# A change to a kernel

A Trainium2 kernel in raw Bass. Each change is traced through the code before it is run; then its result is given, and at the end why.

## The inputs

From the reference program:

~~~python
kernel_name = 'mk_perceiver_d1_seqx_r4_cb2d18'
~~~

The reference program's inputs, by name, type and shape:

~~~text
x: float32 [32, 64, 256]
ctx_1024: float32 [32, 1601, 256]
mask_BxS2_bk0: bool [32, 1601]
L0_xattn_ln_x_g: float32 [256]
L0_xattn_ln_x_b: float32 [256]
L0_xattn_ln_l_g: float32 [256]
L0_xattn_ln_l_b: float32 [256]
L0_xattn_q_gamma: float32 [64]
L0_xattn_k_gamma: float32 [64]
L0_xattn_W_q: float32 [256, 256]
L0_xattn_W_kv: float32 [256, 512]
L0_xattn_W_out: float32 [256, 256]
L0_xattn_b_out: float32 [256]
L0_attn_emb_weight: float32 [32, 16]
L0_attn_qkv_w: float32 [3072, 256]
L0_attn_o_w: float32 [256, 1024]
L0_ffn_w1_w: float32 [1024, 256]
L0_ffn_w1_s: float32 [1024]
L0_ffn_w2_w: float32 [1024, 256]
L0_ffn_w2_s: float32 [1024]
L0_ffn_h1_w: float32 [1024, 1024]
L0_ffn_h1_s: float32 [1024]
L0_ffn_h2_w: float32 [1024, 1024]
L0_ffn_h2_s: float32 [1024]
L0_ffn_w3_w: float32 [256, 1024]
L0_ffn_w3_s: float32 [256]
~~~

## The kernel

This version passes the check below. Parts that the changes do not touch are left out, as marked.

~~~python
from collections import namedtuple
from contextlib import ExitStack
import numpy as np
import concourse.bass as bass
from concourse import mybir
F32 = mybir.dt.float32
BF16 = mybir.dt.bfloat16
I32 = mybir.dt.int32
U8 = mybir.dt.uint8
ALU = mybir.AluOpType
ACT = mybir.ActivationFunctionType
AX = mybir.AxisListType
ds = bass.ds
P = 128
B, S, D = 32, 64, 256
SC = 1601
FC = D // P
ROWS = B * S
RT = ROWS // P
# ... lines 20 to 23 left out
NT = B * KT
EC = 4
ER = NT // EC
# ... lines 27 to 33 left out
HID = 1024
HC = HID // P
BLK = 512
NB = ROWS // BLK
BR = BLK // P
# ... lines 39 to 41 left out
FFW = 2 * FC * HID + 2 * HC * HID + HC * D
PIECE = FFW // RT
# ... lines 44 to 49 left out
def flat(ap):
    return ap.rearrange("p a b -> p (a b)")
def build(nc, t, out):
    ctx = ExitStack()
    with ctx:
        def sb(name, shape, dt):
            return ctx.enter_context(nc.sbuf_tensor(name, shape, dt))
        xres = sb("xres", [P, RT, D], F32)
# ... lines 58 to 68 left out
        neghalf = sb("neghalf", [P, RT * 8], F32)
# ... lines 70 to 78 left out
        hs = sb("hs", [P, 4, HC], F32)
        stats = sb("stats", [P, RT, 6], F32)
        mv = sb("mv", [P, RT, 2], F32)
        var_eps = sb("ve", [P, RT], F32)
        rstd = sb("rstd", [P, RT], F32)
# ... lines 84 to 91 left out
        d_rn = sb("d_rn", [P, D], F32)
        tmp = sb("tmp", [P, 40 * 256], F32)
        ps = [ctx.enter_context(nc.psum_tensor(f"ps{i}", [P, 512], F32)) for i in range(8)]
        def carve(area, at, words, dt=F32):
            assert at + words <= area.shape[1], (at, words)
            piece = area[:, at:at + words]
            return piece if dt == F32 else piece.bitcast(dt)
# ... lines 99 to 131 left out
        def by_turns(at, words, dt=F32):
# ... lines 133 to 158 left out
        cst, cmv, cve, crs = stats[:, 0:G, :], mv[:, 0:G, :], var_eps[:, 0:G], rstd[:, 0:G]
# ... lines 160 to 179 left out
        h1, h2 = ff_weights(2 * FC * HID, HC, HID), ff_weights((2 * FC + HC) * HID, HC, HID)
        w3 = ff_weights(2 * (FC + HC) * HID, HC, D)
# ... lines 182 to 188 left out
        spl = carve(tmp, 8704, 512, BF16).rearrange("p (c n) -> p c n", n=P)
        ath, atl = (area.rearrange("p (c n) -> p c n", n=P) for area in
                    (wo[:, :, :, :].rearrange("p l c n -> p (l c n)"), carve(big, FFW + PIECE, 512, BF16)))
        pT = carve(tmp, 9216, 1024, BF16).rearrange("p (l c n) -> p l c n", l=2, n=P)
        d_rh, d_rl = maskb[:, 0:D // 2].bitcast(BF16), carve(big, FFW + PIECE + 512, D // 2, BF16)
        hb = [carve(tmp, 4096, 4096, BF16).rearrange("p (l c n) -> p l c n", l=2, c=HC),
# ... lines 195 to 203 stand in the diff
        p_scr = nc.dram_tensor("p_scr", [RT, P, 2 * D], BF16, kind="Internal").ap()
        v_scr = nc.dram_tensor("v_scr", [RT, P, 2 * D], BF16, kind="Internal").ap()
        splits = [(st_qkv, wqkv), (wkg[:, :, 0:D], wkx), (wkg[:, :, D:2 * D], wvx), (st_wo, wo)]
        D_RUN = range(1, RT - 3, 2)
        RUN, LAST = range(6, RT - 2, 2), RT + 5
# ... lines 209 to 214 stand in the diff
                m_halves m_terms n_halves n_terms x1_n r_st r_ve r_rs r_n r_g r_hi r_lo r_t r_e
                a_qkv a_raw a_sq a_ss a_vhi a_vlo a_ms a_rr a_qkn a_gq a_hi a_lo a_t a_qp a_kt a_s a_p a_phi a_plo
                a_qst a_pst a_vst
                acc_zero b_ld0 b_ld1 b_qld b_st b_ve b_rs b_n b_hi b_lo b_lo2 b_t b_tl b_eh b_el b_k b_ksq b_klo
                b_ss b_ms b_rr b_s b_sn b_p b_ph b_pl b_pv b_acc
                c_ld0 c_ld1 c_zero c_sel c_sums c_csum c_uh c_ul c_ub c_ot c_step c_on c_oh c_ol c_t c_te c_o c_x
                f_ld f_hi f_lo f_max f_any f_count f_known
                d_qk d_qhi d_qlo d_v d_vhi d_vlo d_s d_sb d_stat d_sub d_ex d_pn d_phi d_plo
# ... lines 223 to 228 left out
        def _(sp):
# ... lines 230 to 232 left out
            sp.dma_start(xres[:, :, :], t["x"].rearrange("(t p) n -> p t n", p=P)).then_inc(q.x_in, 16)
# ... lines 234 to 241 left out
            def a_step(k, p):
                if runs(k, -1):
                    if not isinstance(k, int) or k > 0:
# ... lines 245 to 282 left out
            with sp.Fori(RUN.start, RUN.stop - 1, 2) as k:
# ... lines 284 to 290 left out
            count = sp.value_load(wn[0:1, 0:1], min_val=1, max_val=NT)
# ... lines 292 to 296 left out
            with sp.Fori(0, count, 2 * G) as w:
# ... lines 298 to 301 left out
            sp.wait_ge(q.b_lo, count + 2 * G)
            sp.wait_ge(q.b_lo2, count + 2 * G)
            sp.sem_inc(q.gate, 1)
            sp.wait_ge(q.b_klo, count + G)
            sp.wait_ge(q.b_ksq, count + G)
            sp.wait_ge(q.b_acc, count)
# ... lines 308 to 317 left out
            with sp.Fori(2, RT - 1, 2) as n:
# ... lines 319 to 322 left out
            with sp.Fori(0, RT) as k:
                sp.wait_ge(q.f_lo, k)
                sp.dma_start(wst, t["wff"][ds(k, 1)].rearrange("t p n -> p (t n)")).then_inc(q.f_ld, 16)
            with sp.Fori(0, RT - 1, 2) as n:
# ... lines 327 to 332 left out
        def _(po):
            po.memset(neghalf[:, :], -0.5).then_inc(q.const_set, 1)
# ... lines 335 to 340 left out
            po.tensor_tensor(gq, gq, gk, ALU.mult).then_inc(q.gains, 1)
            po.wait_ge(q.gains, 1)
            po.tensor_scalar(gq, gq, SCALE, None, ALU.mult).then_inc(q.gains, 1)
            po.wait_ge(q.const_set, 5)
            def rows_norm(k):
                po.wait_ge(q.r_ve, k + 2)
                po.tensor_tensor(rstd[:, :], var_eps[:, :], neghalf[:, 0:RT], ALU.pow).then_inc(q.r_rs, 1)
            rows_norm(-1)
            rows_norm(0)
            def a_step(k, p):
                if runs(k, 2):
                    po.wait_ge(q.a_ms, k - 1)
                    po.tensor_tensor(rr[:, ds(k * 8 - 16, 8)], ss[:, ds(k * 8 - 16, 8)], neghalf[:, 0:8],
                                     ALU.pow).then_inc(q.a_rr, 1)
                if runs(k, 5):
                    po.wait_ge(q.a_phi, k - 4)
                    po.tensor_tensor(pls[1 - p][:, 1], pl_a[1 - p], pls[1 - p][:, 0], ALU.subtract).then_inc(q.a_plo, 1)
                if runs(k, 2):
                    row = qkraw[p][:, 0:D].rearrange("p (h d) -> p h d", h=XH)
                    po.wait_ge(q.a_qkn, k - 1)
                    po.tensor_tensor(row, row, gq.rearrange("p (h d) -> p h d", h=1).broadcast_to([P, XH, DH]),
                                     ALU.mult).then_inc(q.a_gq, 1)
                if runs(k, -2):
                    po.wait_ge(q.r_hi, k + 3)
                    if not isinstance(k, int) or k >= 0:
                        po.wait_ge(q.r_t, k + 1)
                    po.tensor_tensor(a_rl[:, p], a_rn[:, p], a_rh[:, p], ALU.subtract).then_inc(q.r_lo, 1)
                if runs(k, 2):
                    po.wait_ge(q.a_hi, k - 1)
                    po.tensor_tensor(qklo[p], qkraw[p], qkhi[p], ALU.subtract).then_inc(q.a_lo, 1)
            for k in range(-2, RUN.start):
                a_step(k, k % 2)
            with po.Fori(RUN.start, RUN.stop - 1, 2) as k:
                for p in range(2):
                    a_step(k + p, p)
            def b_scale(w1):
                po.wait_ge(q.b_ms, w1)
                po.tensor_tensor(sm2[:, :], sm1[:, :], neghalf[:, 0:AH], ALU.pow).then_inc(q.b_rr, G)
            def b_deviations(w1):
                po.wait_ge(q.b_ve, w1)
                po.tensor_tensor(crs, cve, neghalf[:, 0:G], ALU.pow).then_inc(q.b_rs, G)
# ... lines 382 to 385 left out
            po.wait_ge(q.r_n, RT)
# ... lines 387 to 390 left out
            count = po.value_load(wn[0:1, 0:1], min_val=1, max_val=NT)
            def b_low(w1, h):
                half = slice(0, G // 2)
                po.wait_ge(q.b_hi, w1 - G // 2)
                po.tensor_tensor(flat(xcl[h][:, half]), flat(xt[h][:, half]), flat(xch[h][:, half]),
                                 ALU.subtract).then_inc(q.b_lo, G)
# ... lines 397 to 399 left out
            with po.Fori(0, count, 2 * G) as w:
# ... lines 401 to 405 left out
            with po.Fori(0, RT - 1, 2) as n:
                for j in range(2):
                    po.wait_ge(q.c_uh, n + (j + 1))
                    for c in range(FC):
                        po.tensor_tensor(c_ul[j][:, c], acc_heads(n + j, c), c_uh[j][:, c], ALU.subtract).then_inc(q.c_ul, 1)
                    if j == 0:
                        po.wait_ge(q.c_on, n)
                    po.tensor_tensor(c_ub[j].rearrange("p (h d) -> p h d", h=XH),
                                     bv[:, :].rearrange("p (h d) -> p h d", h=XH),
# ... lines 415 to 422 stand in the diff
                    po.wait_ge(q.f_hi, k + 1)
                    po.tensor_tensor(wff[:, 1, ds(k * PIECE, PIECE)], wst, wff[:, 0, ds(k * PIECE, PIECE)],
                                     ALU.subtract).then_inc(q.f_lo, 1)
            for k in range(-3, D_RUN.start):
# ... lines 427 to 443 stand in the diff
            for k, (full, parts) in enumerate(splits):
                if k == 1:
                    act.wait_ge(q.wkg, FC)
                act.activation(parts[:, 0], full, ACT.Copy).then_inc(q.split_hi, 1)
            act.wait_ge(q.small_in, 16 * 8)
            act.activation(bo[:, 0, :], bof[:, :], ACT.Copy).then_inc(q.bo_hi, 1)
            def a_step(k, p):
                loop = not isinstance(k, int)
# ... lines 452 to 456 left out
                if runs(k, 4):
# ... lines 458 to 460 left out
                    act.activation(klt[p], ps[6][:, :].rearrange("p (k n) -> p k n", k=4), ACT.Copy).then_inc(q.a_kt, 1)
                if runs(k, 0):
# ... lines 463 to 465 left out
                    act.activation(aT[p].rearrange("p l c n -> p (l c n)"), ps[7][:, :].bitcast(BF16)[:, 0:4 * P],
                                   ACT.Copy).then_inc(q.r_e, 1)
                if runs(k, 0):
                    act.wait_ge(w_ld[p], 8 * k + (16 - 8 * p))
                    act.activation(wat[:, 0, ds(k * ATP, ATP)], st_at[p], ACT.Copy).then_inc(q.w_hi, 1)
                if runs(k, 5):
# ... lines 472 to 474 left out
                    act.activation(pls[1 - p][:, 0], pl_a[1 - p], ACT.Copy).then_inc(q.a_phi, 1)
                if runs(k, -2):
                    act.wait_ge(q.r_n, k + 3)
                    if loop or k >= 0:
                        act.wait_ge(q.r_t, k + 1)
                    act.activation(a_rh[:, p], a_rn[:, p], ACT.Copy).then_inc(q.r_hi, 1)
                if runs(k, 2):
# ... lines 482 to 484 left out
                    act.activation(qkhi[p], qkraw[p], ACT.Copy).then_inc(q.a_hi, 1)
                if runs(k, 1):
# ... lines 487 to 492 left out
                    act.activation(vst[1 - p][:, 0], ps[2 * (1 - p) + 1][:, 0:D], ACT.Copy).then_inc(q.a_vhi, 1)
            for k in range(-2, RUN.start):
                a_step(k, k % 2)
            with act.Fori(RUN.start, RUN.stop - 1, 2) as k:
                for p in range(2):
                    a_step(k + p, p)
            def b_high(w1, h, k, used):
# ... lines 500 to 503 left out
                act.activation(flat(xch[h][:, half]), flat(xt[h][:, half]), ACT.Copy).then_inc(q.b_hi, G // 2)
# ... lines 505 to 515 left out
            count = act.value_load(wn[0:1, 0:1], min_val=1, max_val=NT)
            def b_tokens(w1):
                act.wait_ge(q.b_t, w1)
                act.activation(xct[:, 0].rearrange("p c n -> p (c n)"), ps[0][:, :].bitcast(BF16),
                               ACT.Copy).then_inc(q.b_eh, G)
# ... lines 521 to 526 left out
            def b_exp(w, columns):
# ... lines 528 to 532 left out
                act.activation(flat(prh), flat(pr), ACT.Copy).then_inc(q.b_ph, G)
            b_tokens(G)
            b_keys(G)
            with act.Fori(0, count, 2 * G) as w:
# ... lines 537 to 546 left out
            b_high(count + 2 * G, 1, 1, True)
            act.wait_ge(q.b_acc, count)
            act.wait_ge(q.b_lo, count + 2 * G)
            act.wait_ge(q.b_lo2, count + 2 * G)
            act.wait_ge(q.b_t, count + G)
            def c_high(n, j, first=False):
                if not first:
                    act.wait_ge(q.c_ot, n - 1)
                for c in range(FC):
                    last = act.activation(c_uh[j][:, c], acc_heads(n, c), ACT.Copy)
                last.then_inc(q.c_uh, 1)
            def c_out_high(n, j):
                act.wait_ge(q.c_on, n + 1)
                act.activation(c_oth[j], c_ot[j], ACT.Copy).then_inc(q.c_oh, 1)
            def c_transposed(n, j):
                act.wait_ge(q.c_t, n + 1)
                act.activation(c_otT[j].rearrange("p l c n -> p (l c n)"), ps[2 + j][:, :].bitcast(BF16)[:, 0:4 * P],
                               ACT.Copy).then_inc(q.c_te, 1)
# ... lines 565 to 567 left out
            with act.Fori(1, RT - 2, 2) as n:
# ... lines 569 to 575 left out
            def row_store(n, bank, at):
                act.wait_ge(q.r_t, at)
                act.activation(rowT[:, :, :, ds(n * P, P)],
                               ps[bank][:, :].bitcast(BF16)[:, 0:4 * P].rearrange("p (l c n) -> p l c n", l=2, c=FC),
                               ACT.Copy).then_inc(q.r_e, 1)
            def d_qk(n, c):
                act.wait_ge(q.d_qk, 4 * n + (c + 1))
                act.activation(qkh[:, 4 * c:4 * c + 4].rearrange("p c n -> p (c n)"), ps[QK_BANKS[c]][:, :], ACT.Copy,
                               scale=SCALE if c < 2 else 1.0).then_inc(q.d_qhi, 1)
            def d_step(k, p):
                if runs(k, 0):
                    for l, done in enumerate((q.d_peh, q.d_pel)):
# ... lines 588 to 594 stand in the diff
                if runs(k, 0):
                    act.wait_ge(q.f_ld, 16 * k + 16)
                    act.activation(wff[:, 0, ds(k * PIECE, PIECE)], wst, ACT.Copy).then_inc(q.f_hi, 1)
                if runs(k, -1):
                    for c in range(2):
                        act.wait_ge(q.d_v, 2 * k + (c + 3))
                        act.activation(vh[1 - p][:, c * 512:c * 512 + 512], ps[c][:, :], ACT.Copy).then_inc(q.d_vhi, 1)
                    act.wait_ge(q.d_sub, k + 2)
                    act.activation(flat(sc), flat(sc), ACT.Exp).then_inc(q.d_ex, 1)
                if runs(k, 0):
                    act.wait_ge(q.d_pv, k + 1)
                    for b in range(2):
                        act.activation(ath[:, :, b * S:b * S + S], ps[6 + b][:, :].rearrange("p (c n) -> p c n", c=AP_),
                                       ACT.Copy).then_inc(q.d_ahi, 1)
                if runs(k, -2):
                    d_qk(k + 2, 0)
                    d_qk(k + 2, 1)
                if runs(k, -1):
                    act.wait_ge(q.d_pn, k + 2)
                    act.activation(flat(sph), flat(sc), ACT.Copy).then_inc(q.d_phi, 1)
# ... lines 615 to 636 stand in the diff
                        act.wait_ge(q.e_hf, HC * n)
                    else:
                        act.wait_ge(q.e_hf, HC * n + (m - 1))
                    act.activation(sil[m % 2], ps[2 * (m % 2)][:, :], ACT.Silu,
# ... lines 641 to 646 stand in the diff
                        if m < 2 and layer == 0:
                            act.wait_ge(q.e_lo, HC * n + HC)
                        else:
# ... lines 650 to 655 stand in the diff
            def moments(st, to, var, sems, k, done, step=1):
                halves, terms = sems
                n = st.shape[1]
                dif, dev, spread = mt[:, 0, 0:n], mt[:, 1, 0:n], mt[:, 2, 0:n]
                v.tensor_tensor(to[:, :, 0], st[:, :, 1], st[:, :, 4], ALU.add).then_inc(halves, step)
                v.tensor_tensor(dif, st[:, :, 1], st[:, :, 4], ALU.subtract).then_inc(halves, step)
                v.tensor_tensor(dev, st[:, :, 2], st[:, :, 5], ALU.add).then_inc(halves, step)
                v.wait_ge(halves, 3 * k)
                v.tensor_scalar(to[:, :, 0], to[:, :, 0], 0.5, None, ALU.mult).then_inc(terms, step)
                v.scalar_tensor_tensor(spread, dif, 0.25, dif, ALU.mult, ALU.mult).then_inc(terms, step)
                v.tensor_scalar(dev, dev, 1.0 / D, LN_EPS, ALU.mult, ALU.add).then_inc(terms, step)
                v.wait_ge(terms, 3 * k)
                v.tensor_tensor(var, dev, spread, ALU.add).then_inc(done, step)
# ... lines 669 to 671 left out
            v.tensor_scalar(maskb[:, :], maskbf, 1.0, -MASKED, ALU.subtract, ALU.mult).then_inc(q.consts_bf, 1)
# ... lines 673 to 683 left out
            for c in range(EC):
                v.tensor_scalar(hot[:, c], iota, pos[:, c:c + 1], actf[:, c:c + 1],
                                ALU.is_equal, ALU.mult).then_inc(q.hot, 1)
# ... lines 687 to 691 left out
            v.tensor_scalar(row128, ps[7][0:1, 0:NT], float(P), None, ALU.mult).then_inc(q.list_sb, 1)
            v.wait_ge(q.list_sb, 3)
            v.scalar_tensor_tensor(wl[:, 1, 0:NT], batch, float(KT), tile1, ALU.mult, ALU.add).then_inc(q.list_sb, 1)
            v.scalar_tensor_tensor(wl[:, 2, 0:NT], batch, float(SC), row128, ALU.mult, ALU.add).then_inc(q.list_sb, 1)
            groups = wl[:, :, 0:NT].rearrange("o k (g i) -> o k g i", i=G)
            for i in range(G - 1, 0, -1):
                high = groups[:, 0, :, G - 1] if i == G - 1 else groups[:, 3, :, 0]
                v.scalar_tensor_tensor(groups[:, 3, :, 0], high, float(1 << BB), groups[:, 0, :, i - 1],
                                       ALU.mult, ALU.add).then_inc(q.list_sb, 1)
                v.wait_ge(q.list_sb, 5 + G - i)
            v.wait_ge(q.x_in, 16)
            def rows_stats(k, src):
                with v.Fori(0, RT - 3, 4) as n:
                    for j in range(4):
                        v.bn_stats(flat(stats[:, ds(n + j, 1), :]), flat(src[:, ds(n + j, 1), :])).then_inc(q.r_st, 1)
                v.wait_ge(q.r_st, (k + 2) * RT)
                moments(stats, mv, var_eps[:, :], rows_moments, k + 2, q.r_ve)
            rows_stats(-1, xres)
            v.wait_ge(q.small_in, 16 * 8)
            v.wait_ge(q.wstage_in, 16 * 2)
            for c in range(FC):
                v.tensor_scalar(wkg[:, c], st_qkv[:, c, D:3 * D], lnx[:, 0, c:c + 1], None, ALU.mult).then_inc(q.wkg, 1)
            for c in range(FC):
                v.tensor_scalar(lnx_b[:, c], onesb[:, :], lnx[:, 1, c:c + 1], None, ALU.mult).then_inc(q.wkg, 1)
            v.wait_ge(q.r_rs, 1)
            with v.Fori(0, RT - 3, 4) as n:
                for j in range(4):
                    v.tensor_scalar(flat(xn1[:, ds(n + j, 1), :]), flat(xres[:, ds(n + j, 1), :]), mv[:, ds(n + j, 1), 0],
                                    rstd[:, ds(n + j, 1)], ALU.subtract, ALU.mult).then_inc(q.x1_n, 1)
                v.wait_ge(q.x1_n, n + 4)
                for j in range(4):
                    v.bn_stats(flat(stats[:, ds(n + j, 1), :]), flat(xn1[:, ds(n + j, 1), :])).then_inc(q.r_st, 1)
            v.wait_ge(q.r_st, 2 * RT)
            moments(stats, mv, var_eps[:, :], rows_moments, 2, q.r_ve)
            for k, (full, parts) in enumerate(splits):
                v.wait_ge(q.split_hi, k + 1)
                v.tensor_tensor(parts[:, 1], full, parts[:, 0], ALU.subtract).then_inc(q.split_lo, 1)
            v.wait_ge(q.bo_hi, 1)
            v.tensor_tensor(bo[:, 1, :], bof[:, :], bo[:, 0, :], ALU.subtract).then_inc(q.bo_lo, 1)
# ... lines 731 to 740 left out
            def a_step(k, p):
                loop = not isinstance(k, int)
# ... lines 743 to 751 left out
                if runs(k, -2):
                    n = k + 2
                    if loop or k >= 0:
                        v.wait_ge(q.r_lo, k + 1)
                    v.scalar_tensor_tensor(a_rn[:, p], flat(xn1[:, ds(n, 1), :]), mv[:, ds(n, 1), 0], lng,
                                           ALU.subtract, ALU.mult).then_inc(q.r_g, 1)
                    v.wait_ge(q.r_g, k + 3)
                    v.scalar_tensor_tensor(a_rn[:, p], a_rn[:, p], rstd[:, ds(n, 1)], lnb,
                                           ALU.mult, ALU.add).then_inc(q.r_n, 1)
                if runs(k, 2):
                    row = qkraw[p].rearrange("p (h d) -> p h d", d=DH)
                    v.wait_ge(q.a_rr, k - 1)
                    v.tensor_tensor(row, row, rr[:, ds(k * 8 - 16, 8)].rearrange("p (h o) -> p h o", o=1)
                                    .broadcast_to([P, 8, DH]), ALU.mult).then_inc(q.a_qkn, 1)
                if runs(k, 0):
                    v.wait_ge(q.w_hi, k + 1)
                    v.tensor_tensor(wat[:, 1, ds(k * ATP, ATP)], st_at[p], wat[:, 0, ds(k * ATP, ATP)],
                                    ALU.subtract).then_inc(q.w_lo, 1)
                if runs(k, 1):
# ... lines 771 to 778 left out
                    v.tensor_tensor(vst[j][:, 1], ps[2 * j + 1][:, 0:D], vst[j][:, 0], ALU.subtract).then_inc(q.a_vlo, 1)
                    v.wait_ge(q.a_ss, k)
                    v.tensor_scalar(ss[:, ds(k * 8 - 8, 8)], ss[:, ds(k * 8 - 8, 8)], 1.0 / DH, RMS_FLOOR,
                                    ALU.mult, ALU.max).then_inc(q.a_ms, 1)
            v.wait_ge(q.r_rs, 2)
            for k in range(-2, RUN.start):
                a_step(k, k % 2)
            with v.Fori(RUN.start, RUN.stop - 1, 2) as k:
                for p in range(2):
                    a_step(k + p, p)
            def b_moments(w1, h):
# ... lines 790 to 793 left out
                moments(cst, cmv, cve, group_moments, w1, q.b_ve, G)
            def b_norm(w1, h):
                v.wait_ge(q.b_rs, w1)
                for i in range(G):
                    v.tensor_scalar(xt[h][:, i], xt[h][:, i], cmv[:, i, 0:1], crs[:, i:i + 1],
                                    ALU.subtract, ALU.mult).then_inc(q.b_n, 1)
# ... lines 800 to 805 left out
            count = v.value_load(wn[0:1, 0:1], min_val=1, max_val=NT)
# ... lines 807 to 809 left out
            def b_keys(w1, c):
                v.wait_ge(q.b_ksq, w1 - G // HP * (HP - 1 - c))
                v.scalar_tensor_tensor(kct[:, 1, c], ps[2 + c][:, :], bk[:, c:c + 1], kct[:, 0, c],
                                       ALU.add, ALU.subtract).then_inc(q.b_klo, G // HP)
            def b_mean_squares(w1):
                v.wait_ge(q.b_ss, w1)
                v.tensor_scalar(sm1[:, :], ps[6][:, 0:AH], 1.0 / DH, RMS_FLOOR, ALU.mult, ALU.max).then_inc(q.b_ms, G)
            def b_scores(w1):
                v.wait_ge(q.b_rr, w1)
                for k in range(2):
                    v.wait_ge(q.b_s, w1 - (1 - k) * G // 2)
                    v.tensor_tensor(pr[:, 2 * k:2 * k + 2].rearrange("p i (h n) -> p (i h) n", n=S),
                                    ps[5 + k][:, :].rearrange("p (k n) -> p k n", n=S),
                                    sm2[:, 8 * k:8 * k + 8].rearrange("p (k o) -> p k o", o=1).broadcast_to([P, 8, S]),
                                    ALU.mult).then_inc(q.b_sn, G // 2)
            def b_low_second(w1, h):
                half = slice(G // 2, G)
                v.wait_ge(q.b_hi, w1)
                v.tensor_tensor(flat(xcl[h][:, half]), flat(xt[h][:, half]), flat(xch[h][:, half]),
                                ALU.subtract).then_inc(q.b_lo2, G)
            def b_low(w):
                v.wait_ge(q.b_ph, w + G)
                v.tensor_tensor(flat(prl), flat(pr), flat(prh), ALU.subtract).then_inc(q.b_pl, G)
            def b_sum(w, i, batch):
# ... lines 834 to 836 left out
                v.tensor_tensor(flat(sums), flat(sums), ps[7 if i % 2 == 0 else 0][:, :], ALU.add)
                v.tensor_tensor(flat(ones), flat(ones), ps[4 if i % 2 == 0 else 1][:, 0:HP], ALU.add).then_inc(q.b_acc, 1)
# ... lines 839 to 845 left out
            with v.Fori(0, count, 2 * G) as w:
# ... lines 847 to 863 left out
            v.wait_ge(q.b_acc, count)
            for j in range(2):
                for b in range(2):
                    v.memset(c_pb[j][b * S:b * S + S, :, :, 1 - b, :].rearrange("p l h n -> p (l h) n"), 0.0
                             ).then_inc(q.c_zero, 1)
            v.wait_ge(q.c_sums, 1)
            v.tensor_copy(csum.rearrange("p t (k h) -> p h t k", h=2),
# ... lines 871 to 880 stand in the diff
                v.wait_ge(q.c_ub, n + 1)
                v.tensor_tensor(c_ot[j], ps[j][:, 0:D], c_ub[j], ALU.add).then_inc(q.c_step, 1)
                v.wait_ge(q.c_step, 3 * n + 2)
                v.reciprocal(sm2[:, 0:XH], sm1[:, 0:XH]).then_inc(q.c_step, 1)
                v.wait_ge(q.c_step, 3 * n + 3)
                heads_ = c_ot[j].rearrange("p (h d) -> p h d", h=XH)
                v.tensor_tensor(heads_, heads_, sm2[:, 0:XH].rearrange("p (h o) -> p h o", o=1)
                                .broadcast_to([P, XH, DH]), ALU.mult).then_inc(q.c_on, 1)
            def c_low(n, j):
                v.wait_ge(q.c_oh, n + 1)
                v.tensor_tensor(c_otl[j], c_ot[j], c_oth[j], ALU.subtract).then_inc(q.c_ol, 1)
            def c_residual(n, j):
                v.wait_ge(q.c_o, n + 1)
                v.tensor_tensor(flat(xres[:, ds(n, 1), :]), flat(xres[:, ds(n, 1), :]), ps[4 + j][:, 0:D],
# ... lines 895 to 899 left out
                c_low(j, j)
            with v.Fori(2, RT - 1, 2) as n:
                for j in range(2):
                    c_normalise(n + j, j)
                    c_residual(n + (j - 2), j)
# ... lines 905 to 911 stand in the diff
                                       SCALE if c < 2 else 1.0,
                                       qkh[:, 4 * c:4 * c + 4].rearrange("p c n -> p (c n)"),
                                       ALU.mult, ALU.subtract).then_inc(q.d_qlo, 1)
            def d_low_max(n):
                v.wait_ge(q.f_lo, n + 1)
                v.tensor_reduce(lowmax[:, ds(n, 1)], wff[:, 1, ds(n * PIECE, PIECE)], AX.X, ALU.max,
                                apply_absolute_value=True).then_inc(q.f_max, 1)
            def heads(values):
                return values[:, :].rearrange("p (k o) -> p k o", o=1).broadcast_to([P, AH, S])
            def d_out(n):
                v.wait_ge(q.d_o, n + 1)
                v.tensor_tensor(flat(xres[:, ds(n, 1), :]), flat(xres[:, ds(n, 1), :]), ps[5][:, 0:D],
# ... lines 924 to 936 stand in the diff
                        v.tensor_tensor(sc[:, 8 * c:8 * c + 8].rearrange("p (c b) n -> p c b n", b=2),
                                        ps[2 + c][:, :].rearrange("p (c b n) -> p c b n", c=4, b=2),
                                        bias[:, 4 * c:4 * c + 4, :].rearrange("p c (o n) -> p c o n", o=1)
                                        .broadcast_to([P, 4, 2, S]), ALU.add).then_inc(q.d_sb, 1)
                    v.wait_ge(q.d_sb, 2 * k + 4)
                    v.tensor_reduce(sm1[:, :], sc, AX.X, ALU.max).then_inc(q.d_stat, 1)
                    v.wait_ge(q.d_stat, 3 * k + 4)
                    v.tensor_tensor(sc, sc, heads(sm1), ALU.subtract).then_inc(q.d_sub, 1)
                    for c in range(2):
                        v.wait_ge(q.d_vhi, 2 * k + (c + 3))
                        v.tensor_tensor(vlo[1 - p][:, c * 512:c * 512 + 512], ps[c][:, :],
                                        vh[1 - p][:, c * 512:c * 512 + 512], ALU.subtract).then_inc(q.d_vlo, 1)
# ... lines 949 to 952 left out
                if runs(k, 0):
                    for b in range(2):
                        v.wait_ge(q.d_ahi, 2 * k + (b + 1))
                        v.tensor_tensor(atl[:, :, b * S:b * S + S], ps[6 + b][:, :].rearrange("p (c n) -> p c n", c=AP_),
                                        ath[:, :, b * S:b * S + S], ALU.subtract).then_inc(q.d_alo, 1)
                if runs(k, -1):
                    v.wait_ge(q.d_stat, 3 * k + 6)
                    v.tensor_tensor(sc, sc, heads(sm3), ALU.mult).then_inc(q.d_pn, 1)
# ... lines 961 to 963 left out
                if runs(k, -1):
                    v.wait_ge(q.d_phi, k + 2)
                    v.tensor_tensor(spl.rearrange("p c n -> p (c n)"), flat(sc), sph.rearrange("p c n -> p (c n)"),
                                    ALU.subtract).then_inc(q.d_plo, 1)
                if runs(k, -2):
                    d_qk(k + 2, 2)
                    d_qk(k + 2, 3)
                if runs(k, 0):
                    d_low_max(k)
            for k in range(-3, D_RUN.start):
                d_step(k, k % 2)
# ... lines 975 to 996 stand in the diff
                        v.wait_ge(q.e_glo, 2 * HC * n)
                    else:
                        v.wait_ge(q.e_lo, HC * n + (m - 1))
                    v.scalar_tensor_tensor(hf[m % 2], ps[2 * (m % 2) + 1][:, :], hs[:, 1, m:m + 1], sil[m % 2],
                                           ALU.mult, ALU.mult).then_inc(q.e_hf, 1)
# ... lines 1002 to 1012 stand in the diff
                    v.tensor_tensor(fo[r % 2][:, :], ps[6 + r % 2][:, 0:D], w3s[:, :], ALU.mult).then_inc(q.e_os, 1)
# ... lines 1014 to 1019 stand in the diff
                last, k = None, 0
                for left, right in pairs:
                    for l, r in passes:
                        last = pe.matmul(to, left(l), right(r), start=start and k == 0,
                                         stop=k == len(pairs) * len(passes) - 1)
# ... lines 1025 to 1065 left out
            def a_step(k, p):
                loop = not isinstance(k, int)
                if runs(k, 0):
                    pe.wait_ge(q.r_lo, k + 1)
                    if loop or k > 0:
                        pe.wait_ge(q.r_e, k)
# ... lines 1072 to 1077 left out
                if runs(k, 1):
                    j = 1 - p
                    pe.wait_ge(q.r_e, k)
# ... lines 1081 to 1117 left out
            with pe.Fori(RUN.start, RUN.stop - 1, 2) as k:
# ... lines 1119 to 1123 left out
            count = pe.value_load(wn[0:1, 0:1], min_val=1, max_val=NT)
# ... lines 1125 to 1187 left out
            with pe.Fori(0, count, 2 * G) as w:
# ... lines 1189 to 1196 left out
            pe.wait_ge(q.b_acc, count)
# ... lines 1198 to 1241 left out
            with pe.Fori(4, RT - 1, 2) as n:
# ... lines 1243 to 1250 left out
            def rows_transpose(bank, parts):
                for l, part in enumerate(parts):
                    for c in range(FC):
                        at = (l * FC + c) * P
                        last = pe.transpose(ps[bank][:, :].bitcast(BF16)[:, at:at + P], part[:, c * P:(c + 1) * P],
                                            ident[:, :])
                last.then_inc(q.r_t, 1)
# ... lines 1258 to 1281 left out
            def d_step(k, p):
                loop = not isinstance(k, int)
# ... lines 1284 to 1288 left out
                            pe.wait_ge(q.d_x, k)
                        for c in range(AP_):
                            last = pe.transpose(ps[4 + l][:, :].bitcast(BF16)[:, c * P:(c + 1) * P], part[:, c, :],
                                                ident[:, :])
                        last.then_inc(q.d_pt, 1)
                if runs(k, -1):
# ... lines 1295 to 1302 stand in the diff
                                              for f in range(FC)]).then_inc(q.d_v, 1)
                if runs(k, 0):
                    pe.wait_ge(q.d_peh, k + 1)
                    pe.wait_ge(q.d_pel, k + 1)
                    pe.wait_ge(q.d_vlo, 2 * k + 2)
                    pe.sem_inc(q.gate, 1)
                    d_attend(p)
                if runs(k, -2):
                    pe.wait_ge(q.r_e, k + (RT + 3))
                    if runs(k, -1):
                        pe.wait_ge(q.d_vlo, 2 * k + 4)
# ... lines 1314 to 1320 left out
                                             lambda r, c=c: rowT[:, r, c, ds((k + 2) * P, P)]) for c in range(FC)])
                        last.then_inc(q.d_qk, 1)
                if runs(k, 0):
                    pe.wait_ge(q.d_ahi, 2 * k + 2)
                    pe.wait_ge(q.d_alo, 2 * k + 2)
# ... lines 1326 to 1357 stand in the diff
                        for k, w in enumerate((w1, w2)):
                            last = product(ps[2 * (m % 2) + k][:, :],
                                           [(lambda l, c=c: w[:, l, c, m * P:(m + 1) * P],
                                             lambda r, c=c: rowT[:, r, c, ds(n * BLK, BLK)]) for c in range(FC)],
                                           passes=passes)
                        last.then_inc(q.e_1, 1)
                    for layer, (w, ready, done) in enumerate(((h1, q.e_g1, q.e_h1), (h2, q.e_g2, q.e_h2))):
                        for m in range(HC):
                            if m < 2:
                                pe.wait_ge(q.e_g2 if layer == 0 else q.e_g1, HC * n + HC * layer)
                            else:
                                pe.wait_ge(ready, HC * n + (m - 1))
                            k = 0
                            for c in range(HC):
                                if m == 0:
                                    if layer == 0:
                                        pe.wait_ge(q.e_lo, HC * n + (c + 1))
                                    else:
                                        pe.wait_ge(q.e_glo, 2 * HC * n + (c + 1))
                                for l, r in passes:
                                    last = pe.matmul(ps[4 + m % 2][:, :], w[:, l, c, m * P:(m + 1) * P],
# ... lines 1379 to 1390 stand in the diff
                feed_forward(PASSES)
def rel_buckets():
    half, exact, far = NBUCK // 2, NBUCK // 4, 128
    table = np.zeros((NBUCK, P), np.float32)
    for m in range(2 * S - 1):
# ... lines 1396 to 1402 left out
def kernel(**inputs):
# ... lines 1404 to 1415 left out
    tiles = np.arange(NT).reshape(EC, ER).T
    arrays = {
# ... lines 1418 to 1421 left out
        "code": np.concatenate([tiles // KT, tiles % KT + 1], axis=1).astype(np.float32),
# ... lines 1423 to 1435 left out
        "hs": np.stack([g[f + k].reshape(HC, P).T for k in ("w1_s", "w2_s", "h1_s", "h2_s")], axis=1),
# ... lines 1437 to 1451 left out
~~~

## The check

Each version is built for the chip and then run in the instruction-level simulator with its race detector on. The run must end, and the outputs must be finite and agree with the reference within bounds. A version can fail by a data race, a semaphore race, a deadlock, NaN or inf, wrong values, a read of memory that it has not written, or a refusal by the build. The simulator fills memory that was never written with NaN and refuses most reads of bytes that still belong to an earlier tile.

## Change 1, to the kernel above

~~~diff
--- before.py
+++ after.py
@@ -195,9 +195,6 @@
               wat[:, :, 0:HC * BLK].rearrange("p l (c n) -> p l c n", n=BLK)]
         hf = [carve(tmp, 8192 + 512 * i, 512) for i in range(2)]
         sil = [carve(tmp, 9216 + 512 * i, 512) for i in range(2)]
-        e_rn = carve(tmp, 8192, 512).rearrange("p (t n) -> p t n", t=2)
-        e_rh = carve(tmp, 8704, 256, BF16).rearrange("p (t n) -> p t n", t=2)
-        e_rl = carve(tmp, 8960, 256, BF16).rearrange("p (t n) -> p t n", t=2)
         def acc_heads(n, c):
             return acc[:, ds(n * 2, 2), c * D:(c + 1) * D].rearrange("p b (h i) -> p h b i", h=XH)
         q_scr = nc.dram_tensor("q_scr", [B, P, 4 * P], BF16, kind="Internal").ap()
@@ -209,6 +206,8 @@
         AHEAD = RT
         def runs(k, behind):
             return not isinstance(k, int) or 0 <= k - behind < RT
+        def norms(k):
+            return not isinstance(k, int) or k + 3 < RT + BR
         names = """x_in work_in small_in wstage_in const_set gains
                 maskbf act ps_set pos_sb hot list_sb consts_bf
                 bias_ps bias_sb bk_ps bk_sb wkg split_hi split_lo w_ld0 w_ld1 w_hi w_lo bo_hi bo_lo
@@ -415,8 +414,13 @@
                                      csum[:, ds(n + j, 1), :].rearrange("p t (h o) -> p (t h) o", o=1)
                                      .broadcast_to([P, XH, DH]), ALU.mult).then_inc(q.c_ub, 1)
             rows_norm(1)
+            def block_deviations(count, at):
+                po.wait_ge(q.r_ve, count)
+                po.tensor_tensor(rstd[:, ds(at, BR)], var_eps[:, ds(at, BR)], neghalf[:, 0:BR], ALU.pow).then_inc(q.r_rs, 1)
             def d_step(k):
-                if runs(k, -3):
+                if isinstance(k, int) and k == RT - 3:
+                    block_deviations(4, 0)
+                if norms(k):
                     po.wait_ge(q.r_hi, k + (RT + 4))
                     po.tensor_tensor(d_rl, d_rn[:, :], d_rh, ALU.subtract).then_inc(q.r_lo, 1)
                 if runs(k, 0):
@@ -427,17 +431,20 @@
                 d_step(k)
             with po.Fori(D_RUN.start, D_RUN.stop) as k:
                 d_step(k)
-            for k in range(D_RUN.stop, RT):
+            for k in range(D_RUN.stop, RT + 1):
                 d_step(k)
-            rows_norm(2)
-            with po.Fori(0, RT - 1, 2) as n:
-                for j in range(2):
-                    po.wait_ge(q.r_hi, n + (2 * RT + j + 1))
-                    po.tensor_tensor(e_rl[:, j], e_rn[:, j], e_rh[:, j], ALU.subtract).then_inc(q.r_lo, 1)
-            with po.Fori(0, NB) as n:
+            def e_block(n, ahead):
                 for m in range(HC):
                     po.wait_ge(q.e_hi, HC * n + (m + 1))
                     po.tensor_tensor(hb[0][:, 1, m], hf[m % 2], hb[0][:, 0, m], ALU.subtract).then_inc(q.e_lo, 1)
+                if ahead:
+                    block_deviations(n + 5, n * BR + BR)
+                    for i in range(BR):
+                        po.wait_ge(q.r_hi, n * BR + (2 * RT + BR + i + 1))
+                        po.tensor_tensor(d_rl, d_rn[:, :], d_rh, ALU.subtract).then_inc(q.r_lo, 1)
+            with po.Fori(0, NB - 1) as n:
+                e_block(n, True)
+            e_block(NB - 1, False)
         @block.scalar
         def _(act):
             act.wait_ge(q.wstage_in, 16 * 2)
@@ -588,7 +595,7 @@
                         act.wait_ge(q.d_pt, 2 * k + (l + 1))
                         act.activation(pT[:, l].rearrange("p c n -> p (c n)"), ps[4 + l][:, :].bitcast(BF16),
                                        ACT.Copy).then_inc(done, 1)
-                if runs(k, -3):
+                if norms(k):
                     act.wait_ge(q.r_n, k + (RT + 4))
                     act.wait_ge(q.r_t, k + (RT + 3))
                     act.activation(d_rh, d_rn[:, :], ACT.Copy).then_inc(q.r_hi, 1)
@@ -615,22 +622,16 @@
                 if runs(k, -2):
                     d_qk(k + 2, 2)
                     d_qk(k + 2, 3)
-                if runs(k, -3):
-                    row_store(k + 3, 0, k + (RT + 4))
+                if norms(k):
+                    row_store((k + 3) % RT if isinstance(k, int) else k + 3, 0, k + (RT + 4))
             for k in range(-3, D_RUN.start):
                 d_step(k, k % 2)
             with act.Fori(D_RUN.start, D_RUN.stop - 1, 2) as k:
                 for i in range(2):
                     d_step(k + i, 1 - i)
-            for k in range(D_RUN.stop, RT):
+            for k in range(D_RUN.stop, RT + 1):
                 d_step(k, k % 2)
-            with act.Fori(0, RT - 1, 2) as n:
-                for j in range(2):
-                    act.wait_ge(q.r_n, n + (2 * RT + j + 1))
-                    act.activation(e_rh[:, j], e_rn[:, j], ACT.Copy).then_inc(q.r_hi, 1)
-                for j in range(2):
-                    row_store(n + j, j, n + (2 * RT + j + 1))
-            with act.Fori(0, NB) as n:
+            def e_block(n, ahead):
                 for m in range(HC):
                     act.wait_ge(q.e_1, HC * n + (m + 1))
                     if m < 2:
@@ -641,6 +642,12 @@
                                    scale=hs[:, 0, m:m + 1]).then_inc(q.e_sil, 1)
                 for layer, (ready, done) in enumerate(((q.e_h1, q.e_g1), (q.e_h2, q.e_g2))):
                     for m in range(HC):
+                        tile = layer * HC + m - 1
+                        if ahead and 0 < tile <= BR:
+                            row_store(n * BR + (BR + tile - 1), (tile - 1) % 2, n * BR + (2 * RT + BR + tile))
+                        if ahead and 0 <= tile < BR:
+                            act.wait_ge(q.r_n, n * BR + (2 * RT + BR + tile + 1))
+                            act.activation(d_rh, d_rn[:, :], ACT.Copy).then_inc(q.r_hi, 1)
                         act.wait_ge(ready, HC * n + (m + 1))
                         act.activation(hb[1 - layer][:, 0, m], ps[4 + m % 2][:, :], ACT.Gelu,
                                        scale=hs[:, 2 + layer, m:m + 1])
@@ -650,6 +657,9 @@
                             act.wait_ge(q.e_glo, 2 * HC * n + (HC * layer + m - 1))
                         act.activation(hf[m % 2], ps[4 + m % 2][:, :], ACT.Gelu,
                                        scale=hs[:, 2 + layer, m:m + 1]).then_inc(done, 1)
+            with act.Fori(0, NB - 1) as n:
+                e_block(n, True)
+            e_block(NB - 1, False)
         @block.vector
         def _(v):
             rows_moments, group_moments = (q.m_halves, q.m_terms), (q.n_halves, q.n_terms)
@@ -871,10 +881,6 @@
                           ps[6][:, 0:RT * XH].rearrange("p (h t k) -> p h t k", h=2, t=RT)).then_inc(q.c_csum, 1)
             def row_stats(n):
                 v.bn_stats(flat(stats[:, ds(n, 1), :]), flat(xres[:, ds(n, 1), :])).then_inc(q.r_st, 1)
-            def row_moments(k):
-                v.wait_ge(q.r_st, (k + 2) * RT)
-                moments(stats, mv, var_eps[:, :], rows_moments, k + 2, q.r_ve)
-                v.wait_ge(q.r_rs, k + 2)
             def c_normalise(n, j):
                 v.wait_ge(q.c_ot, n + 1)
                 v.tensor_tensor(sm1[:, 0:XH], ps[j][:, D:D + XH], flat(csum[:, ds(n, 1), :]), ALU.add).then_inc(q.c_step, 1)
@@ -905,7 +911,9 @@
                     c_low(n + j, j)
             for j in range(2):
                 c_residual(RT - 2 + j, j)
-            row_moments(1)
+            v.wait_ge(q.r_st, 3 * RT)
+            moments(stats, mv, var_eps[:, :], rows_moments, 3, q.r_ve)
+            v.wait_ge(q.r_rs, 3)
             def d_qk(n, c):
                 v.wait_ge(q.d_qhi, 4 * n + (c + 1))
                 v.scalar_tensor_tensor(qkl[:, 4 * c:4 * c + 4].rearrange("p c n -> p (c n)"), ps[QK_BANKS[c]][:, :],
@@ -924,13 +932,22 @@
                                 ALU.add).then_inc(q.d_x, 1)
                 v.wait_ge(q.d_x, n + 1)
                 row_stats(n)
+            def row_norm(n, before):
+                v.wait_ge(q.r_lo, before)
+                v.tensor_scalar(d_rn[:, :], flat(xres[:, ds(n, 1), :]), mv[:, ds(n, 1), 0],
+                                rstd[:, ds(n, 1)], ALU.subtract, ALU.mult).then_inc(q.r_n, 1)
+            def block_moments(count, at):
+                v.wait_ge(q.r_st, 3 * RT + BR + at)
+                tiles = ds(at, BR)
+                moments(stats[:, tiles, :], mv[:, tiles, :], var_eps[:, tiles], rows_moments, count, q.r_ve)
             def d_step(k, p):
                 if runs(k, 1):
                     d_out(k - 1)
-                if runs(k, -3):
-                    v.wait_ge(q.r_lo, k + (RT + 3))
-                    v.tensor_scalar(d_rn[:, :], flat(xres[:, ds(k + 3, 1), :]), mv[:, ds(k + 3, 1), 0],
-                                    rstd[:, ds(k + 3, 1)], ALU.subtract, ALU.mult).then_inc(q.r_n, 1)
+                if isinstance(k, int) and k == RT - 3:
+                    block_moments(4, 0)
+                    v.wait_ge(q.r_rs, 4)
+                if norms(k):
+                    row_norm((k + 3) % RT if isinstance(k, int) else k + 3, k + (RT + 3))
                 if runs(k, -1):
                     v.wait_ge(q.d_s, k + 2)
                     for c in range(2):
@@ -975,22 +992,15 @@
             with v.Fori(D_RUN.start, D_RUN.stop - 1, 2) as k:
                 for i in range(2):
                     d_step(k + i, 1 - i)
-            for k in range(D_RUN.stop, RT):
+            for k in range(D_RUN.stop, RT + 1):
                 d_step(k, k % 2)
-            d_out(RT - 1)
-            row_moments(2)
-            with v.Fori(0, RT - 1, 2) as n:
-                for j in range(2):
-                    v.wait_ge(q.r_lo, n + (2 * RT + j - 1))
-                    v.tensor_scalar(e_rn[:, j], flat(xres[:, ds(n + j, 1), :]), mv[:, ds(n + j, 1), 0],
-                                    rstd[:, ds(n + j, 1)], ALU.subtract, ALU.mult).then_inc(q.r_n, 1)
             v.wait_ge(q.f_max, RT)
             v.tensor_reduce(sm1[:, 0:1], lowmax[:, :], AX.X, ALU.max).then_inc(q.f_max, 1)
             v.wait_ge(q.f_max, RT + 1)
             v.tensor_scalar(lowany[:, :], sm1[:, 0:1], 0.0, None, ALU.is_gt).then_inc(q.f_any, 1)
             v.wait_ge(q.f_count, 1)
             v.tensor_copy(lown[:, :], ps[4][0:1, 0:1]).then_inc(q.f_known, 1)
-            with v.Fori(0, NB) as n:
+            def e_block(n, ahead):
                 for m in range(HC):
                     v.wait_ge(q.e_sil, HC * n + (m + 1))
                     if m < 2:
@@ -1002,11 +1012,17 @@
                     v.wait_ge(q.e_o, BR * n)
                     v.wait_ge(q.e_hf, HC * n + (m + 1))
                     v.tensor_copy(hb[0][:, 0, m], hf[m % 2]).then_inc(q.e_hi, 1)
+                if ahead:
+                    block_moments(n + 5, n * BR + BR)
                 for layer, ready in enumerate((q.e_g1, q.e_g2)):
                     for m in range(HC):
                         v.wait_ge(ready, HC * n + (m + 1))
                         v.tensor_tensor(hb[1 - layer][:, 1, m], hf[m % 2], hb[1 - layer][:, 0, m],
                                         ALU.subtract).then_inc(q.e_glo, 1)
+                        if ahead and layer == 0 and m < BR:
+                            if m == 0:
+                                v.wait_ge(q.r_rs, n + 5)
+                            row_norm(n * BR + (BR + m), n * BR + (2 * RT + BR + m))
                 for r in range(BR):
                     v.wait_ge(q.e_o, BR * n + (r + 1))
                     v.wait_ge(e_out[r % 2], 8 * BR * n + 8 * (r - r % 2))
@@ -1014,6 +1030,9 @@
                     v.wait_ge(q.e_os, BR * n + (r + 1))
                     v.tensor_tensor(fo[r % 2][:, :], fo[r % 2][:, :], flat(xres[:, ds(n * BR + r, 1), :]),
                                     ALU.add).then_inc(q.e_or, 1)
+            with v.Fori(0, NB - 1) as n:
+                e_block(n, True)
+            e_block(NB - 1, False)
         @block.tensor
         def _(pe):
             def product(to, pairs, start=True, passes=PASSES):
@@ -1295,8 +1314,7 @@
                     pe.wait_ge(q.d_qlo, 4 * k + 8)
                     pe.sem_inc(q.gate, 1)
                     d_scores(k + 1)
-                    if runs(k, -2):
-                        pe.wait_ge(q.r_e, k + (RT + 3))
+                    pe.wait_ge(q.r_e, k + (RT + 3))
                     for c in range(2):
                         product(ps[c][:, :], [(lambda l, f=f: rowT[:, l, f, ds((k + 1) * P, P)],
                                                lambda r, f=f: wva[:, r, f, c * 512:c * 512 + 512])
@@ -1326,32 +1344,30 @@
                     atts = (ath, atl)
                     product(ps[5][:, 0:D], [(lambda l, c=c: atts[l][:, c, :], lambda r, c=c: woa[:, r, c, :])
                                             for c in range(AP_)]).then_inc(q.d_o, 1)
-                if runs(k, -3):
+                if norms(k):
                     pe.wait_ge(q.r_lo, k + (RT + 4))
                     if runs(k, -2):
                         pe.wait_ge(q.d_qlo, 4 * k + 9)
+                    elif runs(k, -1):
+                        pe.wait_ge(q.d_vlo, 2 * k + 4)
+                    pe.wait_ge(q.r_e, k + (RT + 3))
                     rows_transpose(0, (d_rh, d_rl))
             for k in range(-3, D_RUN.start):
                 d_step(k, k % 2)
             with pe.Fori(D_RUN.start, D_RUN.stop - 1, 2) as k:
                 for i in range(2):
                     d_step(k + i, 1 - i)
-            for k in range(D_RUN.stop, RT):
+            for k in range(D_RUN.stop, RT + 1):
                 d_step(k, k % 2)
             pe.wait_ge(q.d_x, RT)
-            with pe.Fori(0, RT - 1, 2) as n:
-                for j in range(2):
-                    pe.wait_ge(q.r_lo, n + (2 * RT + j + 1))
-                    pe.wait_ge(q.r_e, n + (2 * RT + j - 1))
-                    rows_transpose(j, (e_rh[:, j], e_rl[:, j]))
-            pe.wait_ge(q.r_e, 3 * RT)
             pe.wait_ge(q.f_any, 1)
             pe.matmul(ps[4][0:1, 0:1], lowany[:, :], onesb[:, 0:1], start=True, stop=True).then_inc(q.f_count, 1)
             pe.wait_ge(q.f_known, 1)
             low_parts = pe.value_load(lown[0:1, 0:1], min_val=0, max_val=P)
             def feed_forward(passes):
                 swapped = [(r, l) for l, r in passes]
-                with pe.Fori(0, NB) as n:
+                def e_block(n, ahead):
+                    pe.wait_ge(q.r_e, n * BR + (2 * RT + BR))
                     for m in range(HC):
                         if m >= 2:
                             pe.wait_ge(q.e_hf, HC * n + (m - 1))
@@ -1379,12 +1395,19 @@
                                                      hb[layer][:, r, c], start=k == 0, stop=k == len(passes) * HC - 1)
                                     k += 1
                             last.then_inc(done, 1)
+                            tile = layer * HC + m - 1
+                            if ahead and 0 <= tile < BR:
+                                pe.wait_ge(q.r_lo, n * BR + (2 * RT + BR + tile + 1))
+                                rows_transpose(tile % 2, (d_rh, d_rl))
                     pe.wait_ge(q.e_glo, 2 * HC * n + 2 * HC)
                     for r_ in range(BR):
                         pe.wait_ge(q.e_os, BR * n + max(r_ - 1, 0))
                         product(ps[6 + r_ % 2][:, 0:D],
                                 [(lambda l, c=c: hb[0][:, l, c, r_ * P:(r_ + 1) * P], lambda r, c=c: w3[:, r, c, :])
                                  for c in range(HC)], passes=swapped).then_inc(q.e_o, 1)
+                with pe.Fori(0, NB - 1) as n:
+                    e_block(n, True)
+                e_block(NB - 1, False)
             with pe.If(low_parts < 1):
                 feed_forward(PASSES[0:2])
             with pe.If(low_parts > 0):
~~~

### Trace

**Step 1, the hunks in order.**
- Carves `e_rn`, `e_rh`, `e_rl` (tmp 8192–9216) are removed.
- `norms(k)` is added: true while k + 3 < RT + BR.
- Pool: `block_deviations` writes a four-column slice of `rstd` (`r_ve` to `r_rs`). `d_step` reaches k = RT, and the E loop becomes `e_block`, whose look-ahead low-part subtractions go into `d_rl`.
- Act: `norms` in D, the `row_store` tile taken mod RT, and E work on `d_rh`, banks 0/1, `r_hi`, `r_e`.
- Vector: `row_moments` goes; `row_norm` and `block_moments` come (`stats`, `mv`, `var_eps`, `d_rn`).
- PE: an unconditional `r_e` wait before `d_v`, waits before the D transposes, transposes inside layer 0 of E into `ps[tile % 2]`, and `r_e` at block entry.

**Step 2, constants and counts.** RT = 16, NB = 4, BR = 4, HC = 8. `D_RUN` is range(1, 13, 2), so the loops cover k = 1..12 and the Python tail covers 13..16. k = RT-3 = 13 is an int, so the special branch is traced exactly once on Pool and on Vector. `norms` holds for k = -3..16, which is 20 tiles: 0..15, then 0..3 again by `(k + 3) % RT`. With 16 from phase A, `r_n`, `r_hi`, `r_lo`, `r_t` and `r_e` end D at 36. E adds 4 for each of n = 0, 1, 2, giving 48. PE's entry wait `n * BR + (2 * RT + BR)` asks 36, 40, 44, 48. These agree.

**Step 3, moments.** Does `block_moments(4, 0)` use the right statistics? It waits `r_st` 3·16+4+0 = 52, that is `d_out` 0..3; Vector at k = 13 has already traced `d_out(12)`. In E, n = 0..2 asks 56, 60, 64, and 64 is the total once `d_out(15)` runs in step 16 through `runs(16, 1)`. The `halves`/`terms` waits are 3·4 = 12 and then 3·(n+5) = 15, 18, 21, following 9 after moments 3. `r_ve` and `r_rs` go 4, then 5, 6, 7, each with one incrementing engine. `mt[:, i, 0:n]` takes n = 4 from the slice. The mean is written under `terms` and waited on, so `row_norm` sees complete `mv`.

**Step 4, old statistics overwritten.** Are `mv[0:4]` and `rstd[0:4]` still needed? D used tiles 0..3 at k = -3..0 on Vector. `rstd` is rewritten by Pool only after `r_ve` 4, which Vector raises later in its FIFO. For E, `mv[4:16]` was last read at k ≤ 12. No live value is lost.

**Step 5, D tail, k = 13.** Vector waits `r_rs` 4. Pool must first finish step 12, which needs `r_hi` 32 and `f_hi` 13 from Act step 12; those need Vector's step-12 norm and PE's step-12 work, not Vector step 13. No cycle. PE then waits `r_lo` 33, `d_qlo` 61 and `r_e` 32. `d_qlo` 61 is low part c = 0 of tile 15, raised by `d_qk(15, ...)` in Vector step 13. The bank list itself is left out, but this is the same 4k+9 formula that earlier trips use.

**Step 6, k = 14..16, bank 0.** At k = 14 PE writes `d_v` for tile 15 into banks 0 and 1. Could Act's store at k = 13 still be reading bank 0? The added `pe.wait_ge(q.r_e, k + (RT + 3))` asks 33, exactly that store. Then the transpose waits `d_vlo` 2·14+4 = 32, both halves of tile 15. At k = 15 it asks `r_e` 34, at k = 16 `r_e` 35; no printed `ps[0]` use remains. `rowT` tiles 0..3 are overwritten after their PE reads at k ≤ 2, and Act reaches them behind a later `r_t`.

**Step 7, removed waits at E entry.** `r_e` ≥ 3·RT is gone. The matmul into `ps[4]` follows `f_any` and `d_x` 16; Act's last read of bank 4 is covered by PE's earlier `d_peh`/`d_pel` waits of 16. `hf`, `sil` and `hb[0]` lie over `spl`, `pT` and other tmp; their first writes follow `e_1`, which PE raises after its D reads. The old `e_rn` bytes no longer carry rows, so `hf` in 8192–9216 can coexist with the look-ahead.

**Step 8, E layer 0, block n = 0, waits by hand.** Vector m = 0: `e_g1` 1, `r_rs` 5, `r_lo` 36, then norm tile 4 (`r_n` 37). Act m = 1: `r_n` 37, copy `d_rh`. Pool: `r_hi` 37, `d_rl`, `r_lo` 37. PE after m = 1 has already incremented `e_h1` to 2, then waits `r_lo` 37 and transposes. Act m = 2: `r_t` 37, store tile 4, then `r_n` 38, which Vector gives after `e_g1` 2 from Act m = 1. PE after m = 4 waits `r_lo` 40; Act m = 4 waits `r_n` 40, which needs `e_g1` 4 from Act m = 3, which needs `e_h1` 4 from PE m = 3. Act m = 5 stores tile 7 at `r_t` 40. No cycle. Pool's deviations follow its eight `e_lo`, and Vector's `block_moments` follows the eight `e_hi`, so Pool and Vector do not cross.

**Step 9, banks 0/1 in E.** Are the first-product banks read out before the first transpose? At m = 0 PE waits `e_lo` up to 8n+8, which follows `e_hf` and so Silu and the multiply. Does tile index 2 overwrite bank 0 before store 0 has read it? There is no direct `r_e` wait here. PE waits `r_lo` 39, from `r_hi` 39, raised by Act's copy at m = 3. That copy sits behind store 0 (m = 2) on Act, whose queue is strict FIFO per the Trainium skill; the kernel also counts only the last of several ACTIVATEs (`last.then_inc(q.c_uh, 1)`). Index 3 in bank 1 follows store 1 likewise. The next block's `e_1` writes follow the `r_e` wait at entry.

**Step 10, single-buffered rows.** `d_rn`: `row_norm` waits for the previous `r_lo`, which follows `r_hi`. `d_rh`: Act's copy follows a `row_store` that waited for the previous transpose. `d_rl`: Pool inherits that through `r_hi`. At each block's first tile, the last store of the previous group supplies the wait. The definitions of `fo` and `w3s` are left out, so overlap with `d_rl` or `maskb` cannot be traced.

**Step 11, legality and last block.** The Pool `pow` operates on SBUF slices, and transposes write bf16 views as before. `e_block(NB - 1, False)` uses n = 3 as a plain int in the same expressions, with no look-ahead. `rowT` writes for block n+1 are disjoint from block n's reads.

**Step 12, weighing.** No fault follows from the printed lines. The riskiest new access is the reuse of bank 0 by the third look-ahead transpose, closed by `pe.wait_ge(q.r_lo, n * BR + (2 * RT + BR + tile + 1))` through Act's ordered copy and store. The forecast is a pass, with the unseen carves the remaining doubt.

Verdict before the run: it passes the check (chance of passing: 83 in 100).

### Result

The version passed the check.

## Why change 1 passed

A near version failed with a data race:

~~~text
PsumBankConflict: PSUM bank conflict (core 0): PE WRITE(ps0) and the earlier Activation READ(ps0) both use PSUM bank 0, partitions 0-31, and nothing orders them: the earlier instruction is Activation instruction #666 and engine PE is only synchronized with Activation instructions through #665.
Prior Instruction I-2149 : ACT Activation wait:S[r_t]>=33 out=[dt.bfloat16@tmp_set:[[20480, 128], [2048, 4], [1, 128]]] in=[dt.bfloat16@ps0_set:[[1024, 128], [1, 512]], 0, 1, 0] func=ActivationFunctionType.Copy  update:S[r_e]++1
[cut]
~~~

From that version to this one:

~~~diff
--- before.py
+++ after.py
@@ -1315,6 +1315,5 @@
                     pe.sem_inc(q.gate, 1)
                     d_scores(k + 1)
-                    if runs(k, -2):
-                        pe.wait_ge(q.r_e, k + (RT + 3))
+                    pe.wait_ge(q.r_e, k + (RT + 3))
                     for c in range(2):
                         product(ps[c][:, :], [(lambda l, f=f: rowT[:, l, f, ds((k + 1) * P, P)],
~~~

The change lets Act store four more tiles after tile 15 in the D tail, at k = 13 to 16. At k = 13 `norms(k)` is true, and `row_store((k + 3) % RT ...)` reads bank 0 once `r_t` reaches 33, then raises `r_e` to 33. At k = 14 PE writes tile 15's value product into `ps[0]`. The old guard `if runs(k, -2):` is false there (14 + 2 = 16), so the wait vanishes. The unconditional `pe.wait_ge(q.r_e, k + (RT + 3))` asks 33, exactly that store.

The near version keeps the old guard. Its message names the Act read waiting `S[r_t]>=33` and updating `r_e`; the PE write is likely the k = 14 product, since the message does not print that instruction. PE's wait `d_qlo` 4·14+8 = 64 reaches Act only through `d_qk(15, 3)`, which is traced just before the store; that is likely #665, with the store #666. So one Act instruction stays unordered.

In the kernel before the change the last D store was at k = 12 (`r_e` 32), and PE's guarded wait at k = 13 asked 32, so nothing was left open at k = 14. The rule, from message and skill page: a PE write and an Act read of one bank and quadrant need ordering.

The trace in hindsight. The forecast was right. Step 6 decided it: it asks whether the k = 13 store may still be reading bank 0 and closes it with `r_e` 33, the wait that the near version's guard drops at k = 14. Step 12 names a different riskiest access, the third look-ahead transpose, whose chain in step 9 recounts correctly (`r_lo` 39, the copy at m = 3, store 0 at m = 2). The message's "synchronized with Activation instructions through #665" agrees with its reliance on Act order. Step 10 left open whether `fo` and `w3s`, whose definitions are not printed, overlap `d_rl` or `maskb`; the passing run shows only that the checker reported no fault from it, and settles nothing for the chip.

To carry over. When a software pipeline's tail gains iterations for one stage, recheck each wait guarded by the old range predicate: here a PE write to a shared PSUM bank needed the `r_e` wait one trip beyond where `runs(k, -2)` ends.
